# A change to a kernel

A Trainium2 kernel in raw Bass. Each change is traced through the code before it is run; then its result is given, and at the end why.

## The inputs

The reference program's inputs, by name, type and shape:

~~~text
x: float32 [3327, 128]
adj: float32 [3327, 3327]
L0_gnn_gcn_w: float32 [128, 128]
L0_gnn_gcn_b: float32 [128]
L0_gnn_ln_g: float32 [128]
L0_gnn_ln_b: float32 [128]
L0_gnn_w_in: float32 [128, 512]
L0_gnn_conv_w: float32 [256, 4]
L0_gnn_conv_b: float32 [256]
L0_gnn_w_xp: float32 [256, 40]
L0_gnn_w_dt: float32 [8, 256]
L0_gnn_b_dt: float32 [256]
L0_gnn_A_log: float32 [256, 16]
L0_gnn_D_skip: float32 [256]
L0_gnn_w_out: float32 [256, 128]
L1_gnn_W: float32 [128, 128]
L2_gnn_gat_W: float32 [3, 128, 128]
L2_gnn_gat_a: float32 [3, 256, 1]
L2_gnn_edge_Wih: float32 [384, 128]
L2_gnn_edge_Whh: float32 [384, 128]
L2_gnn_edge_bih: float32 [384]
L2_gnn_edge_bhh: float32 [384]
L2_gnn_node_Wih: float32 [384, 128]
L2_gnn_node_Whh: float32 [384, 128]
L2_gnn_node_bih: float32 [384]
L2_gnn_node_bhh: float32 [384]
L3_gnn_W1: float32 [64, 128]
L3_gnn_W2: float32 [64, 64]
L3_gnn_W3: float32 [64, 128]
L3_gnn_U1: float32 [2, 128, 128]
L3_gnn_U2: float32 [2, 128, 128]
L3_gnn_ln_g: float32 [128]
L3_gnn_ln_b: float32 [128]
~~~

## The kernel

This version passes the check below. Parts that the changes do not touch are left out, as marked.

~~~python
# ... lines 1 to 3 stand in the diff
F32 = mybir.dt.float32
BF16 = mybir.dt.bfloat16
I32 = mybir.dt.int32
ACT = mybir.ActivationFunctionType
ALU = mybir.AluOpType
AX = mybir.AxisListType.X
ds = bass.ds
N = 3327
P = 128
T = (N + P - 1) // P
NP = T * P
CW = 416
NCH = NP // CW
PW = 2 * P
NPC = NP // PW
BANK = 512
GROUPS = [(g, min(4, T - 4 * g)) for g in range((T + 3) // 4)]
DI = 256
DS = 16
DR = 8
HEADS = 3
# ... lines 25 to 31 stand in the diff
    def __init__(self, nc, name, ctx):
        self.nc, self.name, self.ctx, self.all, self.block = nc, name, ctx, [], None
    def sb(self, what, shape, dt=F32):
        return self.ctx.enter_context(self.nc.sbuf_tensor(f"{self.name}_{what}", shape, dt))
    def ps(self, what, shape, dt=F32):
        return self.ctx.enter_context(self.nc.psum_tensor(f"{self.name}_{what}", shape, dt))
    def sem(self, what):
        self.all.append(self.nc.alloc_semaphore(name=f"{self.name}_{what}"))
        return self.all[-1]
    def sems(self, what, n):
        return [self.sem(f"{what}{b}") for b in range(n)]
class Counter:
    def __init__(self, eng, sem):
        self.eng, self.sem, self.base, self.n, self.outer = eng, sem, 0, 0, []
    def __call__(self, op):
        op.then_inc(self.sem, 1)
        self.n += 1
        self.eng.wait_ge(self.sem, self.base + self.n)
    @contextmanager
    def loop(self, rounds, per):
        with self.eng.Fori(0, rounds) as i:
            self.outer.append((self.base, self.n))
            self.base, self.n = self.base + self.n + i * per, 0
            yield i
            assert self.n == per, f"a round counts {self.n}, not {per}"
        base, n = self.outer.pop()
        self.base, self.n = base, n + rounds * per
def signal(eng, op, sem, value):
    op.then_inc(sem, 1)
    eng.wait_ge(sem, value + 1)
def opens(eng, *sems):
    for s in sems:
        for one in s if isinstance(s, (list, tuple)) else (s,):
            eng.sem_inc(one, 1)
def apart(eng):
    eng.nop(nofuse=True)
# ... lines 68 to 70 left out
        st = Stage(nc, name, ctx)
# ... lines 72 to 75 left out
def pairs(eng, count, body):
    with eng.Fori(0, count // 2) as i:
        body(i, 0)
        body(i, 1)
    if count % 2:
        body(count // 2, 0)
def layer_norm(nc, k, name, src, dst, relu, scale=None, shift=None):
    with stage(nc, name) as st:
        mean, var = st.ps("mean", [P, 2, BANK]), st.ps("var", [P, 2, BANK])
        xc, sq, sd, rs = (st.sb(w, [P, 2, CW]) for w in ("xc", "sq", "sd", "rs"))
        s_mean, s_xc, s_sq, s_var, s_sd, s_out = (st.sems(w, 2) for w in ("mean", "xc", "sq", "var", "sd", "out"))
        s_v = st.sem("v")
# ... lines 88 to 90 left out
        def _(pe):
            opens(pe, s_mean, s_var)
            with pe.Fori(0, NCH // 2) as i:
                for b in range(2):
                    pe.wait_ge(s_xc[b], i + 1)
                    pe.matmul(mean[:, b, :CW], k.avg[:], src[:, cols(i, b)], start=True, stop=True).then_inc(s_mean[b], 1)
                for b in range(2):
                    pe.wait_ge(s_sq[b], i + 2)
                    pe.wait_ge(s_sd[b], i + 1)
                    pe.matmul(var[:, b, :CW], k.avg[:], sq[:, b, :], start=True, stop=True).then_inc(s_var[b], 1)
        @st.block.vector
        def _(v):
            opens(v, s_xc, s_out)
            own = Counter(v, s_v)
            per = 2 if relu else 6
# ... lines 106 to 131 left out
def by_tiles(nc, name, emit, place, width=P, scale=None):
    with stage(nc, name) as st:
        ps = st.ps("ps", [P, len(GROUPS), BANK])
        s_full, s_out = st.sems("full", len(GROUPS)), st.sems("out", 2)
        @st.block.tensor
        def _(pe):
            opens(pe, s_full)
            for g, n in GROUPS:
                for q in range(n):
                    op = emit(pe, ps[:, g, q * width:(q + 1) * width], 4 * g + q)
                op.then_inc(s_full[g], 1)
        def copies(eng, who):
            opens(eng, s_out[who])
            count = 0
            for g, n in GROUPS:
                if g % 2 != who:
                    continue
                eng.wait_ge(s_full[g], 2)
# ... lines 150 to 158 left out
            eng.wait_ge(s_out[who], count + 1)
# ... lines 160 to 168 left out
def rows_times(nc, k, name, src, w, dst, scale=None):
    by_tiles(nc, name, lambda pe, out, t: pe.matmul(out, src[:, t * P:(t + 1) * P], w, start=True, stop=True),
             rows_of(dst), scale=scale)
def spread(nc, k, name, vec, dst):
    with stage(nc, name) as st:
        diag = st.sb("diag", [P, T, P])
        ps = st.ps("ps", [P, len(GROUPS), BANK])
        s_diag, s_full, s_out = st.sem("diag"), st.sem("full"), st.sem("out")
        @st.block.vector
        def _(v):
            opens(v, s_diag)
            for t in range(T):
                v.tensor_scalar(diag[:, t, :], k.ident[:], vec[:, t:t + 1], None, ALU.mult).then_inc(s_diag, 1)
        @st.block.tensor
        def _(pe):
            opens(pe, s_full)
            for g, n in GROUPS:
                pe.wait_ge(s_diag, 4 * g + n + 1)
                pe.matmul(ps[:, g, 0:n * P], k.ones[:], diag[:, 4 * g:4 * g + n, :], start=True, stop=True).then_inc(s_full, 1)
        @st.block.scalar
        def _(a):
            opens(a, s_out)
            for g, n in GROUPS:
                a.wait_ge(s_full, g + 2)
                a.activation(rows_of(dst)(g, n), ps[:, g, 0:n * P], ACT.Copy).then_inc(s_out, 1)
            a.wait_ge(s_out, len(GROUPS) + 1)
# ... lines 195 to 201 left out
def vec_columns():
    at, found = 0, {}
    for name, n in VECS:
        found[name] = at
        at += n
    return found, at
VCOL, NVEC = vec_columns()
def setup(nc, k, d):
    with stage(nc, "setup") as st:
# ... lines 211 to 213 left out
        ps = st.ps("ps", [P, 7, BANK])
        small = st.ps("small", [P, 2 * HEADS])
        s_c, s_x, s_w, s_v, s_m = st.sem("const"), st.sem("x"), st.sem("w"), st.sem("vec"), st.sem("m")
        s_t, s_copy, s_wa, s_own, s_a = st.sem("t"), st.sem("copy"), st.sem("wa"), st.sem("own"), st.sem("act")
# ... lines 218 to 220 left out
        def _(sp):
# ... lines 222 to 225 left out
            sp.dma_start(xr[0:N - full * P, full, :], x[full * P:N, :]).then_inc(s_x, 16)
# ... lines 227 to 275 left out
        def _(v):
# ... lines 277 to 287 left out
            for g, n in GROUPS:
                v.wait_ge(s_t, g + 2)
                own(v.tensor_copy(k.XT[:, 4 * g * P:(4 * g + n) * P], ps[:, g, 0:n * P]))
                v.sem_inc(s_copy, 1)
            for g in range((NW + 3) // 4):
                n = min(4, NW - 4 * g)
                v.wait_ge(s_t, 7 + g + 2)
                for q in range(n):
                    j = 4 * g + q
                    rows, width = (DA if j == AT_W2 else P), (DA if j >= AT_W1 else P)
# ... lines 298 to 302 left out
        def _(pe):
# ... lines 304 to 306 left out
            for g, n in GROUPS:
                for q in range(n):
                    op = pe.transpose(ps[:, g, q * P:(q + 1) * P], xr[:, 4 * g + q, :], k.ident[:])
                op.then_inc(s_t, 1)
            pe.wait_ge(s_w, 16 * (len(WEIGHTS) + 4) + 1)
            for g in range((NW + 3) // 4):
                pe.wait_ge(s_copy, g + 2)
                for q in range(min(4, NW - 4 * g)):
                    j = 4 * g + q
                    rows, width = (DA if j >= AT_W1 else P), (DA if j == AT_W2 else P)
                    op = pe.transpose(ps[0:width, g, q * P:q * P + rows], wr[0:rows, j, 0:width], k.ident[0:rows, 0:rows])
                op.then_inc(s_t, 1)
# ... lines 319 to 322 left out
def adjacency_and_gcn(nc, k, adj, adjT):
    with stage(nc, "gcn") as st:
        row = st.sb("row", [P, 2, NP])
        AT = st.sb("AT", [P, 2, T, PW])
        junk = st.sb("junk", [P, NP], BF16)
        pick = st.sb("pick", [P, P])
        ps, acc = st.ps("ps", [P, 7, BANK]), st.ps("acc", [P, 2, PW])
        s_pad, s_own = st.sem("pad"), st.sem("own")
        s_row, s_deg, s_min = st.sems("row", 2), st.sems("deg", 2), st.sems("min", 2)
        s_tr, s_ev = st.sems("tr", 7), st.sems("ev", 7)
        s_acc, s_agg, s_diag, s_store = st.sems("acc", 2), st.sems("agg", 2), st.sems("diag", 2), st.sems("store", 2)
        @st.block.sync
        def _(sp):
            opens(sp, s_row)
            sp.wait_ge(s_pad, 2)
            def body(i, b):
                c = 2 * i + b
                for r in range(2):
                    sp.wait_ge(s_tr[6], 2 * c + r + 1)
# ... lines 342 to 345 left out
                    if isinstance(c, int) and c == NPC - 1 and r == 1:
                        n = N - (T - 1) * P
                        sp.dma_start(row[0:n, r, 0:N], adj[(T - 1) * P:N, :]).then_inc(s_row[r], 16)
                    else:
                        sp.dma_start(row[:, r, 0:N], adj[ds((2 * c + r) * P, P), :]).then_inc(s_row[r], 16)
            pairs(sp, NPC, body)
        @st.block.gpsimd
        def _(g):
            opens(g, s_pad)
            g.memset(row[:, :, N:NP], 0.0).then_inc(s_pad, 1)
        @st.block.tensor
        def _(pe):
            opens(pe, s_tr, s_acc)
            def body(i, b):
# ... lines 360 to 384 left out
        def _(v):
            opens(v, s_min, s_diag, s_ev[0::2])
            own = Counter(v, s_own)
            def body(i, b):
# ... lines 389 to 395 left out
                for r in range(2):
                    block = AT[:, b, ds(2 * c + r, 1), r * P:(r + 1) * P].rearrange("p o w -> p (o w)")
                    own(v.scalar_tensor_tensor(pick[:], block, 1.0, k.ident[:], ALU.mult, ALU.mult,
                                               accum_out=k.dn[:, ds(2 * c + r, 1)]))
# ... lines 400 to 405 left out
        def _(a):
            opens(a, s_deg, s_agg, s_store, s_ev[1::2])
            def body(i, b):
# ... lines 409 to 416 left out
                signal(a, a.activation(k.OT[:, ds(c * PW, PW)], acc[:, b, :], ACT.Relu,
                                       bias=k.vec[:, VCOL["L0_gnn_gcn_b"]:VCOL["L0_gnn_gcn_b"] + 1]), s_agg[b], i + 1)
# ... lines 419 to 423 left out
def inspect_adjacency(nc, k):
    with stage(nc, "inspect") as st:
        root, low, rowlow = st.sb("root", [P, T]), st.sb("low", [P, 1]), st.sb("rowlow", [1, 1])
        ps = st.ps("ps", [1, P])
        s_deg, s_root, s_low, s_t, s_own = st.sem("deg"), st.sem("root"), st.sem("low"), st.sem("t"), st.sem("own")
# ... lines 429 to 441 left out
        def _(a):
            opens(a, s_root)
            a.wait_ge(s_deg, 2)
            signal(a, a.activation(root[:], k.deg[:], ACT.Sqrt), s_root, 1)
        @st.block.tensor
        def _(pe):
            opens(pe, s_t)
            pe.wait_ge(s_low, 2)
            pe.transpose(ps[:], low[:], k.ident[:]).then_inc(s_t, 1)
def mamba_inputs(nc, k):
    with stage(nc, "min") as st:
# ... lines 453 to 460 left out
        s_own, s_act = st.sem("own"), st.sem("act")
# ... lines 462 to 545 left out
def mamba_scan(nc, k):
    with stage(nc, "scan") as st:
        dA, dB, H = (st.sb(w, [P, 2, 2, CW]) for w in ("dA", "dB", "H"))
        last = st.sb("last", [P, DS, 2])
# ... lines 550 to 553 left out
        s_bb, s_cc, s_dA, s_scan, s_dB, s_hc, s_y = (st.sems(w, 2) for w in ("bb", "cc", "dA", "scan", "dB", "hc", "y"))
        s_yz, s_wo, s_xt, s_own = st.sem("yz"), st.sem("wo"), st.sem("xt"), st.sem("own")
# ... lines 556 to 558 left out
        def _(pe):
            opens(pe, s_bb, s_cc, s_y, s_wo)
            with pe.Fori(0, NCH) as i:
# ... lines 562 to 569 left out
                for n in range(DS):
# ... lines 571 to 577 left out
                    op.then_inc(s_y[n % 2], 1)
# ... lines 579 to 584 left out
        def _(a):
            opens(a, s_dA)
            with a.Fori(0, NCH) as i:
                cols = ds(i * CW, CW)
                for n in range(DS):
                    b, u = n % 2, i * HALF + n // 2
                    a.wait_ge(s_scan[b], u + 1)
                    apart(a)
                    a.activation(dA[:, b, 0, :], k.DT[:, 0, cols], ACT.Exp, scale=k.alog[:, 0, n:n + 1]).then_inc(s_dA[b], 1)
                    a.activation(dA[:, b, 1, :], k.DT[:, 1, cols], ACT.Exp, scale=k.alog[:, 1, n:n + 1]).then_inc(s_dA[b], 1)
        @st.block.vector
        def _(v):
# ... lines 597 to 599 left out
            with own.loop(NCH, 2 * DS + 2) as i:
                cols = ds(i * CW, CW)
                for n in range(DS):
# ... lines 603 to 610 left out
                    v.wait_ge(s_y[b], u + 1)
                    signal(v, v.tensor_tensor(HC[:, b], H[:, b], cc[:, b:b + 1, :CW].to_broadcast([P, 2, CW]), ALU.mult), s_hc[b], u + 1)
                for b in range(2):
                    v.wait_ge(s_y[b], (i + 1) * HALF + 1)
# ... lines 615 to 620 left out
def adjacency_pass(nc, k, name, adjT, finish, per, signs=None):
    with stage(nc, name) as st:
        AT = st.sb("AT", [P, 2, T, PW])
        acc = st.ps("acc", [P, 2, BANK])
        if signs:
            mask = st.sb("mask", [P, 2, T, PW], BF16)
            sacc = st.ps("sacc", [18, 2, BANK])
            s_mask, s_sacc, s_sout = st.sems("mask", 2), st.sems("sacc", 2), st.sems("sout", 2)
        s_load, s_clear, s_acc, s_out = st.sems("load", 2), st.sems("clear", 2), st.sems("acc", 2), st.sems("out", 2)
        s_own = st.sem("own")
        @st.block.sync
        def _(sp):
            opens(sp, s_load)
            def body(i, b):
                sp.wait_ge(s_acc[b], i + 1)
                if signs:
                    apart(sp)
                    sp.wait_ge(s_mask[0], 2 * i + b + 1)
                    sp.wait_ge(s_mask[1], 2 * i + b + 1)
                sp.dma_start(AT[:, b], adjT[ds(2 * i + b, 1)].rearrange("o p t w -> p (o t) w")).then_inc(s_load[b], 16)
            pairs(sp, NPC, body)
        @st.block.tensor
        def _(pe):
            opens(pe, s_acc, *([s_sacc] if signs else []))
            def body(i, b):
# ... lines 646 to 653 left out
                op.then_inc(s_acc[b], 1)
# ... lines 655 to 663 left out
        def _(v):
            opens(v, s_clear, s_out, *([s_mask] if signs else []))
            own = Counter(v, s_own)
            def body(i, b):
# ... lines 668 to 676 left out
                v.wait_ge(s_acc[b], i + 2)
# ... lines 678 to 685 left out
        if signs:
            @st.block.scalar
            def _(a):
                opens(a, s_sout)
                def body(i, b):
                    c = 2 * i + b
                    for s in range(2):
                        a.wait_ge(s_sacc[s], c + 2)
                        signal(a, a.activation(signs[s][:, ds(c * PW, PW)], sacc[:, s, :PW], ACT.Copy), s_sout[s], c + 1)
                pairs(a, NPC, body)
def gru(nc, k, name, sup, w, bi, bh, weight):
    with stage(nc, name) as st:
        ps = st.ps("ps", [P, 2, 4, BANK])
        rg, zg, nt, ng, o = (st.sb(x, [P, 2, CW]) for x in ("r", "z", "nt", "ng", "o"))
        s_ps, s_rz, s_nt, s_n, s_out = (st.sems(x, 2) for x in ("ps", "rz", "nt", "n", "out"))
        s_own = st.sem("own")
# ... lines 702 to 745 left out
def split_gat_vectors(nc, k, V):
    with stage(nc, "split") as st:
        rest = st.sb("rest", [P, T, 6])
        s_own = st.sem("own")
        @st.block.vector
        def _(v):
            own = Counter(v, s_own)
            for part in range(3):
                own(v.tensor_copy(k.V3[:, :, 6 * part:6 * part + 6], V[:]))
                own(v.tensor_tensor(rest[:], V[:], k.V3[:, :, 6 * part:6 * part + 6], ALU.subtract))
                own(v.tensor_copy(V[:], rest[:]))
def attention_logits(nc, k, h, Gp, Gm, E):
    with stage(nc, f"elog{h}") as st:
        ps = st.ps("ps", [P, 2, 2, BANK])
        s_ps, s_out = st.sems("ps", 2), st.sems("out", 2)
        @st.block.tensor
        def _(pe):
            opens(pe, s_ps)
            with pe.Fori(0, NCH // 2) as i:
                for b in range(2):
                    cols = ds((2 * i + b) * CW, CW)
                    pe.wait_ge(s_out[b], 2 * i + 1)
                    for s, (x, y) in enumerate(((Gp, Gm), (Gm, Gp))):
                        pe.matmul(ps[:, b, s, :CW], k.gsel[:, 2 * h, :], x[:, cols], start=True, stop=False)
                        op = pe.matmul(ps[:, b, s, :CW], k.gsel[:, 2 * h + 1, :], y[:, cols], start=False, stop=True)
                    op.then_inc(s_ps[b], 1)
        @st.block.vector
        def _(v):
            opens(v, s_out)
            own = Counter(v, st.sem("own"))
            with own.loop(NCH // 2, 4) as i:
                for b in range(2):
                    cols = ds((2 * i + b) * CW, CW)
                    v.wait_ge(s_ps[b], i + 2)
                    for s in range(2):
                        own(v.tensor_scalar(E[:, s, cols], ps[:, b, s, :CW], 0.2, None, ALU.mult))
                        signal(v, v.tensor_tensor(E[:, s, cols], E[:, s, cols], ps[:, b, s, :CW], ALU.max), s_out[b], 2 * i + s + 1)
def attention_head(nc, k, h, adj, E, SUP):
    with stage(nc, f"head{h}") as st:
# ... lines 785 to 787 left out
        ps, acc = st.ps("ps", [P, 7, BANK]), st.ps("acc", [P, P])
        s_pad, s_own = st.sem("pad"), st.sem("own")
        s_row, s_L, s_P, s_PA = (st.sems(w, 2) for w in ("row", "L", "P", "PA"))
        s_tr, s_ev = st.sems("tr", 7), st.sem("ev")
        s_acc, s_sup = st.sem("acc"), st.sem("sup")
        HT2 = T // 2
        @st.block.gpsimd
        def _(g):
            opens(g, s_pad)
            g.memset(row[:, :, N:NP], 0.0).then_inc(s_pad, 1)
        @st.block.sync
        def _(sp):
            opens(sp, s_row)
            sp.wait_ge(s_pad, 2)
            def body(i):
                for b in range(2):
                    sp.wait_ge(s_PA[b], i + 1)
                    if isinstance(i, int) and b == 1:
                        n = N - (T - 1) * P
                        sp.dma_start(row[0:n, b, 0:N], adj[(T - 1) * P:N, :]).then_inc(s_row[b], 16)
                    else:
                        sp.dma_start(row[:, b, 0:N], adj[ds((2 * i + b) * P, P), :]).then_inc(s_row[b], 16)
            with sp.Fori(0, HT2 - 1) as i:
                body(i)
            body(HT2 - 1)
        @st.block.vector
        def _(v):
# ... lines 815 to 817 left out
            with own.loop(HT2, 8) as i:
                for b in range(2):
# ... lines 820 to 824 left out
                    v.wait_ge(s_tr[6], 2 * i + 1)
# ... lines 826 to 839 left out
                for b in range(2):
# ... lines 841 to 843 left out
                    v.wait_ge(s_acc, 2 * i + b + 2)
# ... lines 845 to 851 left out
        def _(a):
            opens(a, s_P, s_ev)
            with a.Fori(0, HT2) as i:
                def exps(b):
                    a.wait_ge(s_L[b], i + 2)
                    signal(a, a.activation(L[:, b, :], L[:, b, :], ACT.Exp, bias=ml[:, b:b + 1], accum_out=rs[:, b, 0:1]), s_P[b], i + 1)
                exps(0)
                exps(1)
                for b in range(2):
                    a.wait_ge(s_acc, 2 * i + b + 1)
                    for g, n in GROUPS:
                        a.wait_ge(s_tr[g], 2 * i + b + 2)
                        signal(a, a.activation(PT[:, 4 * g:4 * g + n, :], ps[:, g, 0:n * P].rearrange("p (t w) -> p t w", w=P), ACT.Copy),
                               s_ev, (2 * i + b) * 7 + g + 1)
        @st.block.tensor
        def _(pe):
            opens(pe, s_tr, s_acc)
            with pe.Fori(0, HT2) as i:
                for b in range(2):
                    pe.wait_ge(s_PA[b], i + 2)
                    pe.wait_ge(s_ev, (2 * i + b) * 7 + 1)
                    for g, n in GROUPS:
                        for q in range(n):
                            j = 4 * g + q
                            op = pe.transpose(ps[:, g, q * P:(q + 1) * P], L[:, b, j * P:(j + 1) * P], k.ident[:])
                        op.then_inc(s_tr[g], 1)
                    pe.wait_ge(s_sup, 2 * i + b + 1)
                    pe.wait_ge(s_ev, (2 * i + b + 1) * 7 + 1)
                    for j in range(T):
                        op = pe.matmul(acc[:], k.SW[:, j, :], PT[:, j, :], start=j == 0, stop=j == T - 1)
                    op.then_inc(s_acc, 1)
def queries_and_keys(nc, k, name, src, QT, KT):
    with stage(nc, name) as st:
        ps = st.ps("ps", [P, 3, BANK])
        q1 = st.sb("q1", [DA, CW])
        s_a, s_q1, s_q, s_copy = st.sem("a"), st.sem("q1"), st.sem("q"), st.sem("copy")
        @st.block.tensor
        def _(pe):
            opens(pe, s_a, s_q)
            with pe.Fori(0, NCH) as i:
                cols = ds(i * CW, CW)
                pe.wait_ge(s_copy, 2 * i + 1)
                pe.matmul(ps[0:DA, 0, :CW], k.wt[:, AT_W1, 0:DA], src[:, cols], start=True, stop=True)
                pe.matmul(ps[0:DA, 1, :CW], k.wt[:, AT_W3, 0:DA], src[:, cols], start=True, stop=True).then_inc(s_a, 1)
                pe.wait_ge(s_q1, i + 2)
                apart(pe)
                pe.matmul(ps[0:DA, 2, :CW], k.wt[0:DA, AT_W2, 0:DA], q1[:], start=True, stop=True).then_inc(s_q, 1)
        @st.block.scalar
        def _(a):
            opens(a, s_q1, s_copy)
            with a.Fori(0, NCH) as i:
                cols = ds(i * CW, CW)
                a.wait_ge(s_a, i + 2)
                signal(a, a.activation(q1[:], ps[0:DA, 0, :CW], ACT.Copy), s_q1, i + 1)
                signal(a, a.activation(KT[:, cols], ps[0:DA, 1, :CW], ACT.Copy), s_copy, 2 * i + 1)
# ... lines 907 to 1003 stand in the diff
        s_ps, s_out = st.sems("ps", 2), st.sems("out", 2)
        @st.block.tensor
        def _(pe):
            opens(pe, s_ps)
            with pe.Fori(0, NCH // 2) as i:
                for b in range(2):
                    pe.wait_ge(s_out[b], i + 1)
                    for n, (w, x) in enumerate(terms):
                        op = pe.matmul(ps[:, b, :CW], w, x[:, ds((2 * i + b) * CW, CW)], start=n == 0, stop=n == len(terms) - 1)
                    op.then_inc(s_ps[b], 1)
        @st.block.vector
        def _(v):
            opens(v, s_out)
            with v.Fori(0, NCH // 2) as i:
                for b in range(2):
                    cols = ds((2 * i + b) * CW, CW)
                    v.wait_ge(s_ps[b], i + 2)
                    signal(v, v.tensor_tensor(Z[:, cols], first[:, cols], ps[:, b, :CW], ALU.add), s_out[b], i + 1)
def program(nc, d, out, probes=()):
    adjT = nc.dram_tensor("adjT", (NPC, P, T, PW), F32).ap()
    probes = dict(probes)
    def probe(name, buf):
        if name in probes:
            with stage(nc, "probe_" + name) as st:
                s = st.sem("s")
                @st.block.sync
                def _(sp):
                    opens(sp, s)
                    sp.dma_start(probes[name], buf[:]).then_inc(s, 16)
                    sp.wait_ge(s, 17)
    with ExitStack() as ctx:
        def sb(name, shape, dt=F32):
            return ctx.enter_context(nc.sbuf_tensor(name, shape, dt))
        k = Kept()
        k.XT, k.HT, k.OT = sb("XT", [P, NP]), sb("HT", [P, NP]), sb("OT", [P, NP])
        k.ident, k.nident, k.avg, k.ones = (sb(n, [P, P]) for n in ("ident", "nident", "avg", "ones"))
        k.eps, k.vec, k.wt, k.gatw = sb("eps", [P, 1]), sb("vec", [P, NVEC]), sb("wt", [P, NW, P]), sb("gatw", [P, HEADS, P])
        k.wa, k.gsel = sb("wa", [P, 2 * HEADS]), sb("gsel", [18, 6, P])
        k.deg, k.rdeg, k.dinv, k.dn, k.least = (sb(n, [P, T]) for n in ("deg", "rdeg", "dinv", "dn", "least"))
        k.negative = sb("negative", [1, 1], I32)
        with ExitStack() as early:
# ... lines 1045 to 1052 left out
            with nc.sbuf_tensor("SW0", [P, T, P], F32) as k.SW:
# ... lines 1054 to 1068 left out
        with nc.sbuf_tensor("DB", [P, NP], F32) as DB:
# ... lines 1070 to 1076 left out
        with nc.sbuf_tensor("Gp", [18, NP], F32) as Gp, nc.sbuf_tensor("Gm", [18, NP], F32) as Gm:
            with nc.sbuf_tensor("V", [P, T, 6], F32) as V, nc.sbuf_tensor("V3", [P, T, 18], BF16) as k.V3:
# ... lines 1079 to 1084 left out
            with nc.sbuf_tensor("DNB", [P, NP], F32) as DNB:
                spread(nc, k, "spread2", k.dn, DNB)
                gru(nc, k, "gru1", k.OT, AT_EDGE, VCOL["L2_gnn_edge_bih"], VCOL["L2_gnn_edge_bhh"], DNB)
            with nc.sbuf_tensor("E2", [P, 2, NP], F32) as E2:
# ... lines 1089 to 1092 left out
        with nc.sbuf_tensor("DNB2", [P, NP], F32) as DNB:
# ... lines 1094 to 1099 left out
        with nc.sbuf_tensor("ZT", [P, NP], F32) as ZT, nc.sbuf_tensor("Xa", [P, T, P], F32) as Xa:
            src = k.HT
            for n in range(2):
                with nc.sbuf_tensor(f"QT{n}", [DA, NP], F32) as QT, nc.sbuf_tensor(f"KT{n}", [DA, NP], F32) as KT:
# ... lines 1104 to 1109 left out
                with nc.sbuf_tensor(f"RB{n}", [P, NP], F32) as RB:
# ... lines 1111 to 1113 left out
                if n == 0:
                    to_rows(nc, k, "xfrows", k.OT, k.SW)
                    with nc.sbuf_tensor("XaT", [P, NP], F32) as XaT:
# ... lines 1117 to 1119 left out
                else:
                    with nc.sbuf_tensor("XbT", [P, NP], F32) as XbT:
# ... lines 1122 to 1126 left out
def copy_all(nc, k, name, src, dst, scale=1.0):
    with stage(nc, name) as st:
        s = st.sem("s")
# ... lines 1130 to 1132 left out
def finish(nc, k, out):
    with stage(nc, "add") as st:
        s = st.sem("s")
        st.block.vector(lambda v: (opens(v, s), signal(v, v.tensor_tensor(k.XT[:], k.XT[:], k.HT[:], ALU.add), s, 1)))
    to_rows(nc, k, "outrows", k.XT, k.SW)
    with stage(nc, "store") as st:
        s = st.sem("s")
        full = N // P
        @st.block.sync
        def _(sp):
            opens(sp, s)
            sp.dma_start(out[0:full * P, :].rearrange("(t p) d -> p t d", p=P), k.SW[:, 0:full, :]).then_inc(s, 16)
            sp.dma_start(out[full * P:N, :], k.SW[0:N - full * P, full, :]).then_inc(s, 16)
            sp.wait_ge(s, 33)
# ... lines 1147 to 1165 left out
~~~

## The check

Each version is built for the chip and then run in the instruction-level simulator with its race detector on. The run must end, and the outputs must be finite and agree with the reference within bounds. A version can fail by a data race, a semaphore race, a deadlock, NaN or inf, wrong values, a read of memory that it has not written, or a refusal by the build. The simulator fills memory that was never written with NaN and refuses most reads of bytes that still belong to an earlier tile.

## Change 1, to the kernel above

~~~diff
--- before.py
+++ after.py
@@ -1,3 +1,4 @@
+import math
 from contextlib import ExitStack, contextmanager
 import concourse.bass as bass
 from concourse import mybir
@@ -25,7 +26,6 @@
 DA = 64
 MASKED = -9e15
 TOP_P = 0.9
-SEARCH = 24
 class Kept:
     pass
 class Stage:
@@ -907,97 +907,278 @@
                 a.wait_ge(s_q, i + 2)
                 signal(a, a.activation(QT[:, cols], ps[0:DA, 2, :CW], ACT.Copy), s_copy, 2 * i + 2)
 def top_p_attention(nc, k, name, QT, KT, X, Y):
-    LOWEST = -10.43
-    WIDTH = 10.5
+    LOWEST, HIGHEST = -10.43, 0.07
+    ROUNDS, BISECTIONS = 6, 40
+    Q = T // 2
+    E = W = None
     with stage(nc, name) as st:
-        Z, E = st.sb("Z", [P, 2, NP]), st.sb("E", [P, 2, NP])
+        E, W = st.sb("E", [P, 2, 2, NP]), k.OT
         PT, qs, junk = st.sb("PT", [P, T, P]), st.sb("qs", [DA, 2, P]), st.sb("junk", [P, NP], BF16)
-        mx, nmx, S, lo, cand, mass, step, goal, rm, ge = (
-            st.sb(w, [P, 2]) for w in ("mx", "nmx", "S", "lo", "cand", "mass", "step", "goal", "rm", "ge"))
-        lg, ps, acc = st.ps("lg", [P, 4, BANK]), st.ps("ps", [P, 3, BANK]), st.ps("acc", [P, P])
-        s_q, s_lg, s_z, s_max, s_E, s_A = (st.sems(w, n) for w, n in (("q", 2), ("lg", 4), ("z", 4), ("max", 2), ("E", 2), ("A", 2)))
-        s_tr, s_ev, s_acc, s_y, s_own = st.sem("tr"), st.sem("ev"), st.sem("acc"), st.sem("y"), st.sem("own")
-        H2 = T // 2
-        @st.block.tensor
-        def _(pe):
-            opens(pe, s_lg, s_tr, s_acc)
-            with pe.Fori(0, H2) as i:
-                for b in range(2):
-                    pe.wait_ge(s_q[b], i + 2)
+        part = st.sb("part", [P, 2, 2, NCH])
+        mx, nmx, mu, S, lnS, goal, rS, r4, rm = (st.sb(w, [P, 2, 2]) for w in ("mx", "nmx", "mu", "S", "lnS", "goal", "rS", "r4", "rm"))
+        t, d = st.sb("t", [P, 2, 2]), st.sb("d", [P, 2, 2])
+        F, f, gain, mid, away, far, width, hit, dd, dt, s2, sg = (
+            st.sb(w, [P, 2]) for w in ("F", "f", "gain", "mid", "away", "far", "width", "hit", "dd", "dt", "s2", "sg"))
+        bracket, side = st.sb("bracket", [P, 2, 2]), st.sb("side", [P, 2, 2], I32)
+        e, half, tau, extra = st.sb("e", [P, 2]), st.sb("half", [P, 2]), st.sb("tau", [P, 2]), st.sb("extra", [P, 2])
+        below, above, thr, open_ = (st.sb(w, [P, 2]) for w in ("below", "above", "thr", "open"))
+        top, cum, keep = st.sb("top", [P, 2, 8]), st.sb("cum", [P, 2, 8]), st.sb("keep", [P, 2, 8])
+        one8, count, some = st.sb("one8", [P, 8]), st.sb("count", [1, 1]), st.sb("some", [1, 1], I32)
+        lg, ps, acc, flag = st.ps("lg", [P, 3, BANK]), st.ps("ps", [P, 3, BANK]), st.ps("acc", [P, P]), st.ps("flag", [1, 2])
+        s_q, s_lg, s_z, s_max, s_E, s_lnS, s_A, s_tr, s_ev, s_acc, s_y = (
+            st.sem(w) for w in ("q", "lg", "z", "max", "E", "lnS", "A", "tr", "ev", "acc", "y"))
+        s_t, s_tau, s_extra, s_s2, s_sg, s_open, s_flag, s_own, s_pool, s_rare = (
+            st.sem(w) for w in ("t", "tau", "extra", "s2", "sg", "open", "flag", "own", "pool", "rare"))
+        def over_pairs(eng, body, own=None, per=0):
+            body(0, 0)
+            with (own.loop(Q // 2 - 1, 2 * per) if own else eng.Fori(0, Q // 2 - 1)) as i:
+                body(2 * i + 1, 1)
+                body(2 * i + 2, 0)
+            body(Q - 2, (Q - 2) % 2)
+            body(Q - 1, (Q - 1) % 2)
+        def is_last(p):
+            return isinstance(p, int) and p == Q - 1
+        def is_first(p):
+            return isinstance(p, int) and p == 0
+        @st.block.tensor
+        def _(pe):
+            opens(pe, s_lg, s_tr, s_acc, s_flag)
+            def logits(p):
+                for q in range(2):
+                    pe.wait_ge(s_q, 2 * p + q + 2)
                     for j in range(NCH):
-                        m = j % 4
-                        pe.wait_ge(s_z[m], 2 * (2 * i + b) + j // 4 + 1)
-                        pe.matmul(lg[:, m, :CW], qs[:, b, :], KT[:, j * CW:(j + 1) * CW], start=True, stop=True).then_inc(s_lg[m], 1)
-                for b in range(2):
-                    u = 2 * i + b
-                    pe.wait_ge(s_A[b], i + 2)
+                        c = NCH * q + j
+                        pe.wait_ge(s_z, 2 * NCH * p + max(c - 2, 0) + 1)
+                        pe.matmul(lg[:, c % 3, :CW], qs[:, q, :], KT[:, j * CW:(j + 1) * CW], start=True, stop=True).then_inc(s_lg, 1)
+            def products(p, b):
+                for q in range(2):
+                    u = 2 * p + q
+                    pe.wait_ge(s_A, u + 2)
                     for g, n in GROUPS:
                         pe.wait_ge(s_ev, 7 * u + max(0, g - 2) + 1)
-                        for q in range(n):
-                            j = 4 * g + q
-                            op = pe.transpose(ps[:, g % 3, q * P:(q + 1) * P], E[:, b, j * P:(j + 1) * P], k.ident[:])
+                        for r in range(n):
+                            j = 4 * g + r
+                            op = pe.transpose(ps[:, g % 3, r * P:(r + 1) * P], E[:, b, q, j * P:(j + 1) * P], k.ident[:])
                         op.then_inc(s_tr, 1)
                     pe.wait_ge(s_y, u + 1)
                     pe.wait_ge(s_ev, 7 * (u + 1) + 1)
                     for j in range(T):
                         op = pe.matmul(acc[:], PT[:, j, :], X[:, j, :], start=j == 0, stop=j == T - 1)
                     op.then_inc(s_acc, 1)
+            def body(p, b):
+                if not is_first(p):
+                    products(p - 1, 1 - b)
+                if not is_last(p):
+                    logits(p + 1)
+                pe.wait_ge(s_open, p + 2)
+                apart(pe)
+                pe.matmul(flag[:], k.ones[:, 0:1], open_[:], start=True, stop=True).then_inc(s_flag, 1)
+            logits(0)
+            over_pairs(pe, body)
+            products(Q - 1, (Q - 1) % 2)
         @st.block.scalar
         def _(a):
-            opens(a, s_q, s_z, s_E, s_ev, s_y)
-            with a.Fori(0, H2) as i:
-                for b in range(2):
-                    u = 2 * i + b
-                    a.wait_ge(s_lg[3], 4 * i + 1)
-                    signal(a, a.activation(qs[:, b, :], QT[:, ds(u * P, P)], ACT.Copy), s_q[b], i + 1)
-                    a.wait_ge(s_A[b], i + 1)
+            opens(a, s_q, s_z, s_E, s_lnS, s_ev, s_y)
+            def exponentials(p, b):
+                for q in range(2):
+                    u = 2 * p + q
+                    a.wait_ge(s_lg, (NCH * (u - 1) if not isinstance(u, int) or u > 1 else 0) + 1)
+                    signal(a, a.activation(qs[:, q, :], QT[:, ds(u * P, P)], ACT.Copy), s_q, u + 1)
+                if not isinstance(p, int) or p > 1:
+                    a.wait_ge(s_tr, 14 * (p - 1) + 1)
+                for q in range(2):
+                    u = 2 * p + q
                     for j in range(NCH):
-                        m = j % 4
-                        a.wait_ge(s_lg[m], 2 * u + j // 4 + 2)
-                        signal(a, a.activation(Z[:, b, j * CW:(j + 1) * CW], lg[:, m, :CW], ACT.Copy), s_z[m], 2 * u + j // 4 + 1)
-                    a.wait_ge(s_max[b], i + 2)
-                    a.wait_ge(s_tr, 14 * i + 1)
-                    signal(a, a.activation(E[:, b, 0:N], Z[:, b, 0:N], ACT.Exp, bias=nmx[:, b:b + 1], accum_out=S[:, b:b + 1]), s_E[b], i + 1)
-                for b in range(2):
-                    u = 2 * i + b
+                        a.wait_ge(s_lg, NCH * u + j + 2)
+                        n = min(CW, N - j * CW)
+                        signal(a, a.activation(E[:, b, q, j * CW:j * CW + n], lg[:, (NCH * q + j) % 3, :n], ACT.Copy,
+                                               accum_out=part[:, b, q, j:j + 1]), s_z, NCH * u + j + 1)
+                for q in range(2):
+                    a.wait_ge(s_max, 2 * p + q + 2)
+                    signal(a, a.activation(E[:, b, q, 0:N], E[:, b, q, 0:N], ACT.Exp, bias=nmx[:, b, q:q + 1],
+                                           accum_out=S[:, b, q:q + 1]), s_E, 2 * p + q + 1)
+                signal(a, a.activation(lnS[:, b, :], S[:, b, :], ACT.Ln), s_lnS, p + 1)
+            def results(p, b):
+                for q in range(2):
+                    u = 2 * p + q
                     a.wait_ge(s_acc, u + 1)
                     for g, n in GROUPS:
                         a.wait_ge(s_tr, 7 * u + g + 2)
                         signal(a, a.activation(PT[:, 4 * g:4 * g + n, :], ps[:, g % 3, 0:n * P].rearrange("p (t w) -> p t w", w=P), ACT.Copy),
                                s_ev, 7 * u + g + 1)
                     a.wait_ge(s_acc, u + 2)
-                    signal(a, a.activation(Y[:, ds(u, 1), :].rearrange("p o w -> p (o w)"), acc[:], ACT.Copy, scale=rm[:, b:b + 1]), s_y, u + 1)
+                    signal(a, a.activation(Y[:, ds(u, 1), :].rearrange("p o w -> p (o w)"), acc[:], ACT.Copy, scale=rm[:, b, q:q + 1]), s_y, u + 1)
+            def body(p, b):
+                if not is_first(p):
+                    results(p - 1, 1 - b)
+                if not is_last(p):
+                    exponentials(p + 1, 1 - b)
+            exponentials(0, 0)
+            over_pairs(a, body)
+            results(Q - 1, (Q - 1) % 2)
+        @st.block.gpsimd
+        def _(g):
+            opens(g, s_tau, s_extra, s_sg)
+            own = Counter(g, s_pool)
+            own(g.memset(e[:], 2.718281828459045))
+            own(g.memset(half[:], 0.5))
+            def spread_of(p):
+                g.wait_ge(s_s2, p + 2)
+                signal(g, g.tensor_tensor(sg[:], s2[:], half[:], ALU.pow), s_sg, p + 1)
+            def body(p, b):
+                for r in range(ROUNDS + 1):
+                    n = (ROUNDS + 1) * p + r + 1
+                    g.wait_ge(s_t, n + 1)
+                    apart(g)
+                    x = t[:, r % 2, :] if r < ROUNDS else bracket[:, 1, :]
+                    signal(g, g.tensor_tensor(tau[:], e[:], x, ALU.pow), s_tau, n)
+                    if r < ROUNDS - 1:
+                        if r:
+                            own(g.tensor_tensor(dt[:], t[:, r % 2, :], t[:, 1 - r % 2, :], ALU.subtract))
+                        signal(g, g.tensor_tensor(extra[:], tau[:], r4[:, b, :], ALU.mult), s_extra, (ROUNDS - 1) * p + r + 1)
+                if not is_last(p):
+                    spread_of(p + 1)
+            spread_of(0)
+            over_pairs(g, body, own, ROUNDS - 2)
         @st.block.vector
         def _(v):
-            opens(v, s_max, s_A)
+            opens(v, s_max, s_A, s_t, s_s2, s_open)
             own = Counter(v, s_own)
-            own(v.memset(E[:, :, N:NP], 0.0))
-            with own.loop(H2, 2 + 3 + 7 * SEARCH + 4) as i:
-                for b in range(2):
-                    for m in range(4):
-                        v.wait_ge(s_z[m], 2 * (2 * i + b) + 3)
-                    own(v.tensor_reduce(mx[:, b:b + 1], Z[:, b, 0:N], AX, ALU.max))
-                    signal(v, v.tensor_scalar(nmx[:, b:b + 1], mx[:, b:b + 1], -1.0, None, ALU.mult), s_max[b], i + 1)
-                for b in range(2):
-                    v.wait_ge(s_E[b], i + 2)
-                own(v.tensor_scalar(goal[:], S[:], TOP_P, None, ALU.mult))
-                own(v.tensor_scalar(lo[:], mx[:], LOWEST, None, ALU.add))
-                own(v.memset(step[:], WIDTH / 2))
+            own(v.memset(E[:, :, :, N:NP], 0.0))
+            own(v.memset(W[:, N:NP], 0.0))
+            own(v.memset(one8[:], 1.0))
+            def maxima(p, b):
+                for q in range(2):
+                    v.wait_ge(s_z, NCH * (2 * p + q + 1) + 1)
+                    own(v.tensor_reduce(mx[:, b, q:q + 1], E[:, b, q, 0:N], AX, ALU.max))
+                    signal(v, v.tensor_scalar(nmx[:, b, q:q + 1], mx[:, b, q:q + 1], -1.0, None, ALU.mult), s_max, 2 * p + q + 1)
+                own(v.tensor_reduce(mu[:, b, :], part[:, b], AX, ALU.add))
+                own(v.scalar_tensor_tensor(mu[:, b, :], mu[:, b, :], 1.0 / N, nmx[:, b, :], ALU.mult, ALU.add))
+            def first_guess(p, b):
+                v.wait_ge(s_E, 2 * p + 3)
+                v.wait_ge(s_lnS, p + 2)
+                own(v.reciprocal(rS[:, b, :], S[:, b, :]))
+                own(v.tensor_scalar(r4[:, b, :], rS[:, b, :], 4.0, None, ALU.mult))
+                own(v.tensor_scalar(goal[:, b, :], S[:, b, :], TOP_P, None, ALU.mult))
+                own(v.tensor_tensor(s2[:], lnS[:, b, :], mu[:, b, :], ALU.subtract))
+                signal(v, v.tensor_scalar(s2[:], s2[:], -math.log(N), 0.005, ALU.add, ALU.max), s_s2, p + 1)
+                own(v.scalar_tensor_tensor(f[:], s2[:], 2.0, mu[:, b, :], ALU.mult, ALU.add))
+                own(v.memset(bracket[:, 0, :], LOWEST))
+                own(v.memset(bracket[:, 1, :], HIGHEST))
+                v.wait_ge(s_sg, p + 2)
+                own(v.tensor_scalar(gain[:], sg[:], math.sqrt(2) / 0.1755, None, ALU.mult))
+                own(v.scalar_tensor_tensor(f[:], sg[:], -1.28 * math.sqrt(2), f[:], ALU.mult, ALU.add))
+                signal(v, v.tensor_scalar(t[:, 0, :], f[:], -10.2, -0.01, ALU.max, ALU.min), s_t, (ROUNDS + 1) * p + 1)
+            def search_round(p, b, r):
+                n = (ROUNDS + 1) * p + r + 1
+                now, last = r % 2, 1 - r % 2
+                v.wait_ge(s_tau, n + 1)
+                for q in range(2):
+                    own(v.scalar_tensor_tensor(junk[:, 0:N], E[:, b, q, 0:N], tau[:, q:q + 1], E[:, b, q, 0:N],
+                                               ALU.is_ge, ALU.mult, accum_out=F[:, q:q + 1]))
+                own(v.tensor_tensor(f[:], F[:], rS[:, b, :], ALU.mult))
+                own(v.tensor_scalar(side[:, 0, :], f[:], TOP_P, None, ALU.is_ge))
+                own(v.tensor_scalar(side[:, 1, :], f[:], TOP_P, None, ALU.is_lt))
+                for end in range(2):
+                    apart(v)
+                    op = v.copy_predicated(bracket[:, end, :], side[:, end, :], t[:, now, :])
+                    if r < ROUNDS - 1 or end == 0:
+                        own(op)
+                    else:
+                        signal(v, op, s_t, n + 1)
+                if r == ROUNDS - 1:
+                    return
+                v.wait_ge(s_extra, (ROUNDS - 1) * p + r + 2)
+                own(v.scalar_tensor_tensor(d[:, now, :], extra[:], -TOP_P, f[:], ALU.add, ALU.add))
+                if r:
+                    own(v.tensor_tensor(dd[:], d[:, now, :], d[:, last, :], ALU.subtract))
+                    own(v.scalar_tensor_tensor(dd[:], dd[:], -1.0, dd[:], ALU.mult, ALU.max))
+                    own(v.tensor_scalar(dd[:], dd[:], 1e-9, None, ALU.max))
+                    own(v.reciprocal(dd[:], dd[:]))
+                    own(v.scalar_tensor_tensor(far[:], dt[:], -1.0, dt[:], ALU.mult, ALU.max))
+                    own(v.tensor_tensor(far[:], far[:], dd[:], ALU.mult))
+                    own(v.scalar_tensor_tensor(far[:], gain[:], 1.0 / 3.0, far[:], ALU.mult, ALU.max))
+                    own(v.scalar_tensor_tensor(gain[:], gain[:], 3.0, far[:], ALU.mult, ALU.min))
+                own(v.tensor_tensor(far[:], d[:, now, :], gain[:], ALU.mult))
+                own(v.tensor_tensor(far[:], far[:], t[:, now, :], ALU.add))
+                own(v.tensor_tensor(mid[:], bracket[:, 0, :], bracket[:, 1, :], ALU.add))
+                own(v.tensor_tensor(width[:], bracket[:, 1, :], bracket[:, 0, :], ALU.subtract))
+                own(v.scalar_tensor_tensor(mid[:], mid[:], 0.5, far[:], ALU.mult, ALU.subtract))
+                own(v.scalar_tensor_tensor(away[:], mid[:], -1.0, mid[:], ALU.mult, ALU.max))
+                own(v.scalar_tensor_tensor(hit[:], away[:], 2.0, width[:], ALU.mult, ALU.is_ge))
+                own(v.tensor_tensor(mid[:], mid[:], hit[:], ALU.mult))
+                signal(v, v.tensor_tensor(t[:, last, :], far[:], mid[:], ALU.add), s_t, n + 1)
+            def bisect(b):
+                n = 0
+                v.sem_clear(s_rare)
+                for op in (lambda: v.memset(thr[:], 0.0), lambda: v.memset(width[:], 0.5)):
+                    op().then_inc(s_rare, 1)
+                v.wait_ge(s_rare, 2)
+                with v.Fori(0, BISECTIONS):
+                    v.sem_clear(s_rare)
+                    v.tensor_tensor(tau[:], thr[:], width[:], ALU.add).then_inc(s_rare, 1)
+                    v.wait_ge(s_rare, 1)
+                    for q in range(2):
+                        v.scalar_tensor_tensor(junk[:, 0:N], E[:, b, q, 0:N], tau[:, q:q + 1], E[:, b, q, 0:N],
+                                               ALU.is_ge, ALU.mult, accum_out=F[:, q:q + 1]).then_inc(s_rare, 1)
+                        v.wait_ge(s_rare, 2 + q)
+                    v.tensor_tensor(hit[:], F[:], goal[:, b, :], ALU.is_ge).then_inc(s_rare, 1)
+                    v.wait_ge(s_rare, 4)
+                    v.tensor_tensor(hit[:], hit[:], width[:], ALU.mult).then_inc(s_rare, 1)
+                    v.wait_ge(s_rare, 5)
+                    v.tensor_tensor(thr[:], thr[:], hit[:], ALU.add).then_inc(s_rare, 1)
+                    v.wait_ge(s_rare, 6)
+                    v.tensor_scalar(width[:], width[:], 0.5, None, ALU.mult).then_inc(s_rare, 1)
+                    v.wait_ge(s_rare, 7)
+            def threshold(p, b):
+                v.wait_ge(s_tau, (ROUNDS + 1) * (p + 1) + 1)
+                for q in range(2):
+                    own(v.scalar_tensor_tensor(W[:, 0:N], E[:, b, q, 0:N], tau[:, q:q + 1], E[:, b, q, 0:N],
+                                               ALU.is_lt, ALU.mult, accum_out=below[:, q:q + 1]))
+                    apart(v)
+                    own(v.max(top[:, q, :], W[:]))
+                own(v.tensor_tensor(above[:], S[:, b, :], below[:], ALU.subtract))
+                for q in range(2):
+                    own(v.tensor_tensor_scan(cum[:, q, :], one8[:], top[:, q, :], above[:, q:q + 1], ALU.mult, ALU.add))
+                own(v.tensor_tensor(open_[:], cum[:, :, 7], goal[:, b, :], ALU.is_lt))
+                own(v.tensor_tensor(hit[:], above[:], goal[:, b, :], ALU.is_ge))
+                signal(v, v.tensor_tensor(open_[:], open_[:], hit[:], ALU.add), s_open, p + 1)
+                own(v.tensor_tensor(cum[:], cum[:], top[:], ALU.subtract))
+                for q in range(2):
+                    own(v.tensor_scalar(keep[:, q, :], cum[:, q, :], goal[:, b, q:q + 1], 2.0, ALU.is_ge, ALU.mult))
+                own(v.tensor_tensor(keep[:], keep[:], top[:], ALU.add))
+                own(v.tensor_reduce(thr[:], keep[:], AX, ALU.min))
+                v.wait_ge(s_flag, p + 2)
                 apart(v)
-                with own.loop(SEARCH, 7):
-                    own(v.tensor_tensor(cand[:], lo[:], step[:], ALU.add))
-                    for b in range(2):
-                        own(v.scalar_tensor_tensor(junk[:, 0:N], Z[:, b, 0:N], cand[:, b:b + 1], E[:, b, 0:N],
-                                                   ALU.is_ge, ALU.mult, accum_out=mass[:, b:b + 1]))
-                    own(v.tensor_tensor(ge[:], mass[:], goal[:], ALU.is_ge))
-                    own(v.tensor_tensor(ge[:], ge[:], step[:], ALU.mult))
-                    own(v.tensor_tensor(lo[:], lo[:], ge[:], ALU.add))
-                    own(v.tensor_scalar(step[:], step[:], 0.5, None, ALU.mult))
-                for b in range(2):
-                    own(v.scalar_tensor_tensor(E[:, b, 0:N], Z[:, b, 0:N], lo[:, b:b + 1], E[:, b, 0:N],
-                                               ALU.is_ge, ALU.mult, accum_out=mass[:, b:b + 1]))
-                    own(v.tensor_scalar(mass[:, b:b + 1], mass[:, b:b + 1], 1e-12, None, ALU.max))
-                    signal(v, v.reciprocal(rm[:, b:b + 1], mass[:, b:b + 1]), s_A[b], i + 1)
+                own(v.tensor_reduce(count[:], flag[:], AX, ALU.add))
+                own(v.tensor_scalar(some[:], count[:], 0.5, None, ALU.is_ge))
+                apart(v)
+                found = v.value_load(some[0:1, 0:1])
+                with v.If(found != 0):
+                    bisect(b)
+                for q in range(2):
+                    own(v.scalar_tensor_tensor(E[:, b, q, 0:N], E[:, b, q, 0:N], thr[:, q:q + 1], E[:, b, q, 0:N],
+                                               ALU.is_ge, ALU.mult, accum_out=F[:, q:q + 1]))
+                    own(v.tensor_scalar(F[:, q:q + 1], F[:, q:q + 1], 1e-12, None, ALU.max))
+                    signal(v, v.reciprocal(rm[:, b, q:q + 1], F[:, q:q + 1]), s_A, 2 * p + q + 1)
+            def body(p, b):
+                for r in range(ROUNDS):
+                    search_round(p, b, r)
+                    if r == 3 and not is_last(p):
+                        maxima(p + 1, 1 - b)
+                threshold(p, b)
+                if not is_last(p):
+                    first_guess(p + 1, 1 - b)
+            maxima(0, 0)
+            first_guess(0, 0)
+            start = own.n
+            body(0, 0)
+            per = own.n - start
+            with own.loop(Q // 2 - 1, 2 * per) as i:
+                body(2 * i + 1, 1)
+                body(2 * i + 2, 0)
+            body(Q - 2, (Q - 2) % 2)
+            body(Q - 1, (Q - 1) % 2)
 def add_products(nc, k, name, terms, Z, first):
     with stage(nc, name) as st:
         ps = st.ps("ps", [P, 2, BANK])
~~~

### Trace

1. The hunks, in order.
 - `import math` is added and `SEARCH = 24` removed.
 - In `top_p_attention`, `Z` goes, `E` becomes `[P, 2, 2, NP]`, and `W = k.OT`.
 - Many small tiles are added. PSUM becomes `lg` with 3 banks, `ps` with 3, plus `acc` and `flag`.
 - Semaphores become single ones.
 - The tensor queue gets `logits`, `products` and a flag matmul. The scalar queue gets `exponentials` and `results`.
 - A gpsimd block computes powers. The vector block does a 6-round search, a `max` over 8, and a rare bisection inside `v.If`.

2. Constants. T = 26, Q = 13, NCH = 8 and there are 7 GROUPS. `over_pairs` runs p = 0, then 5 rounds giving p = 1..10, then 11 and 12. The parities are 0, 1, 0, ..., 1, 0, so b = p % 2 everywhere. The vector block writes out the same order by hand.

3. Space. The old `Z` + `E` take 2·2·3328·4 = 53248 bytes per partition, and the new `E` takes 2·2·3328·4 = 53248. The new small tiles add about 1 KiB. PSUM needs 3 + 3 + 1 + 1 = 8 banks if `flag` has its own bank. The old layout was 4 + 3 + 1, so the freed `lg` bank covers it. There are 21 semaphores before and after.

4. Could `lg` be overwritten early? Chunk c (0..15) uses bank c % 3 and waits `16p + max(c-2,0) + 1` on `s_z`. After chunk c-3 is copied the value is 16p + c - 1, exactly the wait. For c ≤ 2 the wait is 16p + 1, which means the whole former pair. The reader waits `NCH*u + j + 2`, the value after matmul c. This closes.

5. `qs[:, q]` is rewritten for u after `s_lg` ≥ 8(u-1) + 1, so all matmuls of u-2 are finished. `s_q` reaches u + 2, and the tensor queue waits `2p + q + 2`. The two agree.

6. Is `E[:, b]` reused safely? `exponentials(p)` for p > 1 waits `s_tr` ≥ 14(p-1) + 1, so all transposes of pair p-2 are done. Those followed `s_A`, hence every vector read and mask of that pair. The same chain covers `part` and `S`. The read of `part` for `mu` comes after the `s_max` signal but before `s_A`, so its overwrite two pairs later is ordered.

7. Column 3327 is cleared by `v.memset(E[:, :, :, N:NP], 0.0)` under `own`, ahead of any `s_A`. The last chunk copies n = min(416, 3327 - 2912) = 415 columns, so the pad survives for the transposes. `W[:, N:NP]` is also cleared before `v.max`.

8. The `s_t` and `s_tau` ladder. `first_guess(p)` brings `s_t` to 7p + 2. Rounds 0..5 bring it to 7p + 3 .. 7p + 8. Gpsimd waits 7p + r + 2 for r = 0..6, which matches. `s_tau` after r is 7p + r + 2. The search waits `n + 1` = 7p + r + 2, and `threshold` waits 7(p+1) + 1 = 7p + 8, the r = 6 value. `s_extra` has five counts per pair, 5p + r + 2 on both sides.

9. Does gpsimd read a changing `t`? In round r it finishes `dt` and then signals `s_extra`. Vector writes `t[:, last, :]` only after waiting for that. In round 5 only `t[:, 1, :]` is read for `tau`. `bracket[:, 1, :]` is read for r = 6 after the signalled predicated copy, and is reset only after `threshold` has seen that `tau`. Gpsimd rewrites `tau` and `extra` only after the next `s_t`, which follows their readers. `dt` needs t0 and t1, both written by r = 1.

10. `s2` and `sg`: `s_s2` reaches p + 2, gpsimd waits p + 2, and `s_sg` likewise. Gpsimd calls `spread_of(p+1)` after its seven powers. Vector calls `first_guess(p+1)` after `threshold`, so the orders agree.

11. Counters. Gpsimd `own` is used for `dt` at r = 1..4, four times per body, and `per` is ROUNDS - 2 = 4, so the loop counts 8. Vector measures `per` from body 0, which contains `maxima` and `first_guess`, as do bodies 1..10. The bisection uses `s_rare`, so the `If` changes no `own` count.

12. `s_rare`: each `sem_clear` follows a wait on the same queue that saw every earlier increment (2, then 7 per trip). The seven increments are one add, two sums, two `hit` steps, `thr` and `width`. No increment is pending at a clear.

13. Deadlock. Pair 0: logits, copies, maxima, exponentials, guess, search. At r = 3 vector needs pair 1's copies, which scalar and tensor provide without pair 0's `s_A`. Tensor then does the flag matmul after `s_open`, vector continues, and `s_A` frees `products(0)` in body 1. Scalar does `results(0)` and then `exponentials(2)`, needed at r = 3 of body 1. Tensor issues `products(0)` before `logits(2)`, so no cycle arises. Body 12 has no logits, and the trailing `products(12)` and `results(12)` finish.

14. `products` waits `7u + max(0,g-2) + 1` on `s_ev`; bank g % 3 needs 7u + g - 1 for g ≥ 3, which matches. `PT` waits `s_acc` ≥ u + 1, and `acc` waits `s_y` ≥ u + 1. `rm` for p + 2 is written after the flag of p + 2, which tensor reaches after `products(p+1)`, whose `s_y` waits cover `results(p)`.

15. Could `flag` and `acc` collide? Vector reads `flag` before `s_A`, and tensor next writes `acc` after it. Scalar's read of `acc` for u = 23 and the last flag matmul have no edge between them. Were both tiles in one bank, that would be a collision under the Trainium skill's PSUM rule. Eight banks hold them apart, and `flag` needs the bank that `lg` gave up. The allocator's rounding is not printed, so this stays a residual risk.

16. Operands. `copy_predicated` takes an I32 mask written by comparisons. `flag` is read from PSUM by vector, never by gpsimd, and gpsimd's operands are all in SBUF. The Trainium skill does not say whether gpsimd takes `pow`. `value_load` reads `some` after an `own` wait.

17. Values. `above` is the mass at or above `tau`, and eight sorted candidates are scanned on top. `keep` adds 2 to those whose preceding sum already reaches the goal, so the minimum is the last kept weight. When eight do not suffice, or `above` already passes the goal, `open_` is nonzero and the bisection replaces `thr`. Low convergence in six rounds therefore costs time, not accuracy. `s2` is floored at 0.005, `dd` at 1e-9 and `S` is at least about 1, so no NaN arises.

18. Is `k.OT` live across this call? The call and its neighbours are in the omitted lines. `to_rows(... k.OT, k.SW)` comes after it for n = 0, which is consistent with `k.OT` being produced later. For n = 1 nothing printed reads it afterwards, except possibly omitted lines.

19. Weighing. No printed line gives a certain fault. The riskiest new access is the overwrite of `E[:, b]` two pairs later, closed by `a.wait_ge(s_tr, 14 * (p - 1) + 1)`. What remains is the unseen life of `k.OT`, the bank of `flag`, and the build's view of `pow`. The forecast is a pass with those reservations.

Verdict before the run: it passes the check (chance of passing: 69 in 100).

### Result

The version passed the check.

## Why change 1 passed

A near version failed with a data race:

~~~text
PsumBankConflict: PSUM bank conflict (core 0): Activation READ(topp0_lg) and the earlier PE WRITE(topp0_lg) both use PSUM bank 0, partitions 0-31, and nothing orders them: the earlier instruction is PE instruction #7617 and engine Activation is only synchronized with PE instructions through #7615.
Prior Instruction I-7271 :  PE Matmult wait:S[topp0_z]>=7 out=[dt.float32@topp0_lg_set:[[1536, 128], [1, 416]]] in=[dt.float32@KT0_set:[[3328, 64], [1, 416]], dt.float32@topp0_qs_set+128:[[256, 64], [1, 128]]] start_tensor_calc=True stop_tensor_calc=True tile_size=(64, 128) tile_position=(0, 0)  update:S[topp0_lg]++1
[cut]
~~~

From that version to this one:

~~~diff
--- before.py
+++ after.py
@@ -948,7 +948,7 @@
                     pe.wait_ge(s_q, 2 * p + q + 2)
                     for j in range(NCH):
-                        n = NCH * (2 * p + q) + j
-                        pe.wait_ge(s_z, max(n - 2, 0) + 1 if isinstance(n, int) else n - 1)
-                        pe.matmul(lg[:, j % 3, :CW], qs[:, q, :], KT[:, j * CW:(j + 1) * CW], start=True, stop=True).then_inc(s_lg, 1)
+                        c = NCH * q + j
+                        pe.wait_ge(s_z, 2 * NCH * p + max(c - 2, 0) + 1)
+                        pe.matmul(lg[:, c % 3, :CW], qs[:, q, :], KT[:, j * CW:(j + 1) * CW], start=True, stop=True).then_inc(s_lg, 1)
             def products(p, b):
                 for q in range(2):
@@ -992,5 +992,5 @@
                         a.wait_ge(s_lg, NCH * u + j + 2)
                         n = min(CW, N - j * CW)
-                        signal(a, a.activation(E[:, b, q, j * CW:j * CW + n], lg[:, j % 3, :n], ACT.Copy,
+                        signal(a, a.activation(E[:, b, q, j * CW:j * CW + n], lg[:, (NCH * q + j) % 3, :n], ACT.Copy,
                                                accum_out=part[:, b, q, j:j + 1]), s_z, NCH * u + j + 1)
                 for q in range(2):
~~~

The place that breaks most easily is the reuse of three `lg` banks over sixteen chunks per pair. The passing lines count both halves with `c = NCH * q + j`, pick bank `c % 3`, and wait `2 * NCH * p + max(c - 2, 0) + 1`. For c ≥ 3 that is 16p + c - 1, the value `s_z` reaches once chunk c-3, the bank's last user, is copied. For c ≤ 2 it is 16p + 1, the whole former pair.

The near version kept the same distance of three chunks but picked bank `j % 3`, which restarts at each q. Eight is no multiple of three, so chunk 8 (q = 1, j = 0) returned to bank 0, last used by chunk 6. It waited only `S[topp0_z]>=7`, meaning chunks 0 to 5 were copied; chunk 6 raises `s_z` to 8. The message shows that matmul, with `qs_set+128` and bank 0. Activation was synchronized through PE #7615, likely chunk 6, and the write is #7617, two matmuls later.

The rule is the message's: two engines on one bank and quadrant need an order. The Trainium skill's PSUM page says the same and reports `PSUM_COLLISION` on trn2. The near version on a chip: not run.

The trace in hindsight. The forecast was right. Step 4 decided it: it recounted chunk c against chunk c-3 at 16p + c - 1 and covered c ≤ 2, which is exactly the near version's fault. Step 15's "Eight banks hold them apart" rests on unprinted allocator placement; the simulator reported no conflict there, but the bank of `flag` is still not shown. Step 16's doubt about `pow` on gpsimd is settled for the build and the simulator only. Step 18 rested on left-out lines about the life of `k.OT`; the check passed with it as scratch.

To carry over. When PSUM banks rotate over chunks in nested loops, check that bank index and semaphore wait use the same running chunk number, especially at the inner loop's restart when its length is no multiple of the bank count.
